# A change to a kernel

A Trainium2 kernel in raw Bass. Each change is traced through the code before it is run; then its result is given, and at the end why.

## The inputs

From the reference program:

~~~python
kernel_name = 'mk_macaron_d1_jaxref_r8_57b42b'
~~~

The reference program's inputs, by name, type and shape:

~~~text
L0_attn_x: float32 [32, 256, 128]
L0_attn_W_qk: float32 [128, 256]
L0_attn_b_qk: float32 [256]
L0_attn_W_v: float32 [128, 256]
L0_attn_b_v: float32 [256]
L0_attn_W_g: float32 [128, 256]
L0_attn_b_g: float32 [256]
L0_attn_W_o: float32 [256, 128]
L0_attn_b_o: float32 [128]
L0_ffn_Wfc_s: float32 [128, 512]
L0_ffn_bfc_s: float32 [512]
L0_ffn_Wproj_s: float32 [512, 128]
L0_ffn_bproj_s: float32 [128]
L0_ffn_Wr: float32 [128, 8]
L0_ffn_Wfc: float32 [8, 128, 512]
L0_ffn_bfc: float32 [8, 512]
L0_ffn_Wproj: float32 [8, 512, 128]
L0_ffn_bproj: float32 [8, 128]
~~~

## The kernel

This version passes the check below. Parts that the changes do not touch are left out, as marked.

~~~python
from contextlib import ExitStack
import numpy as np
import concourse.bass as bass
from concourse import mybir
F32 = mybir.dt.float32
F32R = mybir.dt.float32r
U32 = mybir.dt.uint32
ALU = mybir.AluOpType
ACT = mybir.ActivationFunctionType
AX = mybir.AxisListType
ds = bass.ds
P = 128
SEQ = 256
HEADS, KD, VD = 16, 8, 16
VB = HEADS * VD
HID = 512
NE = 8
EX = NE + 1
TOK = 512
SUB = TOK // P
CH = HID // P
LN_EPS = 1e-5
RMS_EPS = float(np.finfo(np.float32).eps)
DENOM_LO, DENOM_HI = 1.0, 50000.0
H_RING, HL_RING, UP_RING, Y_RING, T_RING = 3, 6, 3, 3, 2
CAUSAL = 3 * P
C_ID, C_IOTA, C_QLOW, C_KLOW, C_END = 0, P, P + NE, P + NE + 1, P + NE + 2
def ffn_phase(nc, m, name, load, store):
    tiles = m["tokens"] // TOK
    ctx = ExitStack()
    with ctx:
        def sb(n, shape, dt=F32):
            return ctx.enter_context(nc.sbuf_tensor(f"{name}_{n}", shape, dt))
        def pb(n):
            return ctx.enter_context(nc.psum_tensor(f"{name}_{n}", [P, 512], F32))
        def sem(n):
            return ctx.enter_context(nc.semaphore(f"{name}_{n}"))
        x, w_hi, w_lo, const = m["x"], m["w_hi"], m["w_lo"], m["const"]
        wr, b_up, b_down = m["wr"], m["b_up"], m["b_down"]
        ident = const[:, C_ID:C_ID + P]
# ... lines 41 to 73 left out
        t_ps = pb("t")
        r_ps = pb("r")
# ... lines 76 to 80 left out
        preset = sem("preset")
# ... lines 82 to 89 left out
        STATS = 2 * SUB
        ROUTER = 7 + 2 * SUB
        block = ctx.enter_context(nc.Block())
        def first(t):
            return isinstance(t, int) and t == 0
        @block.sync
        def _(sp):
            def spread_gates(t):
                sp.wait_ge(gate_t_done, t + 1)
                if not first(t):
                    sp.wait_ge(gates_a, 16 * t)
                    sp.wait_ge(gates_b, 16 * t)
                sp.dma_start(m["gate_dram"], gate_t[0:NE, :]).then_inc(gates_out, 16)
                sp.wait_ge(gates_out, 16 * (t + 1))
                half = NE // 2
                if not first(t):
                    sp.wait_ge(y_taken, EX * (t - 1) + half + 1)
                sp.dma_start(gate_bc[:, 0:half, :], m["gate_dram"][0:half, :].partition_broadcast(P)).then_inc(gates_a, 16)
                if not first(t):
                    sp.wait_ge(y_taken, EX * t)
                sp.dma_start(gate_bc[:, half:, :], m["gate_dram"][half:, :].partition_broadcast(P)).then_inc(gates_b, 16)
            def store_x(t):
                sp.wait_ge(x_updated, t + 1)
                sp.dma_start(m["out_dram"][:, ds(SUB * t, SUB), :], x[:, ds(SUB * t, SUB), :]).then_inc(stored, 16)
            if load:
                sp.dma_start(x[:, 0:SUB, :], m["x_dram"][:, 0:SUB, :]).then_inc(loaded_x0, 16)
                for dst, src in ((const[:], m["const_dram"]), (wr[:], m["wr_dram"]),
                                 (b_up[:], m["b_up_dram"]), (b_down[:], m["b_down_dram"])):
                    sp.dma_start(dst, src).then_inc(loaded_small, 16)
                for e in range(EX):
                    if e >= 2:
                        sp.wait_ge(w_lo_done, e - 1)
                    up, down = m["w_dram"][e]
                    sp.dma_start(stage[e % 2][:, 0:HID], up).then_inc(loaded_w[e], 16)
                    sp.dma_start(stage[e % 2][:, HID:].rearrange("p (c n) -> p c n", c=CH), down)\
                      .then_inc(loaded_w[e], 16)
                    if e == 0:
                        sp.dma_start(x[:, SUB:2 * SUB, :], m["x_dram"][:, SUB:2 * SUB, :]).then_inc(loaded_x1, 16)
                    if e == 2:
                        spread_gates(0)
                sp.dma_start(x[:, 2 * SUB:, :], m["x_dram"][:, 2 * SUB:, :]).then_inc(loaded_x, 16)
            else:
                spread_gates(0)
            def tile(t):
                spread_gates(t + 1)
                if store:
                    store_x(t)
            tile(0)
            with sp.Fori(1, tiles - 1) as t:
                tile(t)
            if store:
                store_x(tiles - 1)
                sp.wait_ge(stored, 16 * tiles)
            sp.wait_ge(gates_out, 16 * tiles)
        @block.tensor
        def _(pe):
            def prep_turn(t):
                pe.wait_ge(xn_done, SUB * (t + 1))
                if not isinstance(t, int) or t > 1:
                    pe.wait_ge(x_updated, t - 1)
                for j in range(SUB):
                    last = pe.transpose(t_ps[:, j * P:(j + 1) * P], xn[:, j, :], ident)
                last.then_inc(xn_turned, 1)
            def prep_logits(t):
                pe.wait_ge(xf_done, t + 1)
                if not first(t):
                    pe.wait_ge(gate_t_done, t)
                for j in range(SUB):
                    last = pe.matmul(r_ps[:, j * NE:(j + 1) * NE], xf[:, j * P:(j + 1) * P], wr[:],
                                     start=True, stop=True)
                last.then_inc(logits_done, 1)
            def prep_gates(t):
                pe.wait_ge(router_step, ROUTER * (t + 1))
                for j in range(SUB):
                    last = pe.transpose(r_ps[0:EX, j * P:(j + 1) * P], gate[:, j, :], ident)
                last.then_inc(gate_turned, 1)
# ... lines 166 to 207 left out
            def is_last(t):
                return isinstance(t, int) and t == tiles - 1
# ... lines 210 to 238 left out
        def _(act):
            def prep_take(t):
                act.wait_ge(xn_turned, t + 1)
                if not first(t):
                    act.wait_ge(xs_done, t)
                    act.wait_ge(logits_done, t)
                act.activation(xf[:], t_ps[:], ACT.Copy).then_inc(xf_done, 1)
            def prep_gates(t):
                act.wait_ge(gate_turned, t + 1)
                if not first(t):
                    act.wait_ge(gates_out, 16 * t)
                    act.wait_ge(down_done, EX * (t - 1) + 1)
                act.activation(gate_t[:], r_ps[0:EX, :], ACT.Copy).then_inc(gate_t_done, 1)
            def split_weights(e):
                act.wait_ge(loaded_w[e], 32)
                act.activation(w_hi[:, e, :], stage[e % 2][:], ACT.Copy).then_inc(w_hi_done, 1)
            def tile(t, prep=True):
                for e in range(EX):
                    if prep:
                        if e == 4:
                            prep_take(t + 1)
                        if e == 7:
                            prep_gates(t + 1)
                    for s in range(2):
                        half = 2 * e + s
                        buf = h[half % H_RING]
                        if not first(t) or half >= H_RING:
                            act.wait_ge(lo_done, 2 * EX * t + half - H_RING + 1)
                        for k in range(2):
                            q = 2 * half + k
                            act.wait_ge(up_done, EX * CH * t + q + 1)
                            act.activation(buf[:, k * TOK:(k + 1) * TOK], up_ps[q % UP_RING][:],
                                           ACT.Gelu_apprx_tanh, bias=b_up[:, CH * e + q % CH:CH * e + q % CH + 1])\
                               .then_inc(gelu_done, 1)
                        act.wait_ge(gelu_done, EX * CH * t + 2 * half + 2)
                        if not first(t) or half >= HL_RING:
                            act.wait_ge(down_done, EX * t + e - HL_RING // 2 + 1)
                        act.activation(h_hi[half % HL_RING][:], buf[:], ACT.Copy).then_inc(hi_done, 1)
                    if load and first(t) and e + 1 < EX:
                        split_weights(e + 1)
            if load:
                split_weights(0)
            prep_take(0)
            prep_gates(0)
            tile(0)
            with act.Fori(1, tiles - 1) as t:
                tile(t)
            tile(tiles - 1, prep=False)
        @block.vector
        def _(dve):
            def prep_stats(t):
                if load:
                    if isinstance(t, int) and t < 2:
                        dve.wait_ge((loaded_x0, loaded_x1)[t], 16)
                    else:
                        dve.wait_ge(loaded_x, 16)
                if not first(t):
                    dve.wait_ge(rstd_done, t)
                    dve.wait_ge(xn_done, SUB * t)
                for j in range(SUB):
                    dve.bn_stats(stats[:, j, :], x[:, ds(SUB * t + j, 1), :].squeeze(1)).then_inc(stats_step, 1)
                dve.wait_ge(stats_step, STATS * t + SUB)
                dve.memset(carrier[:], 0.0)
                for j in range(SUB):
                    dve.bn_aggr(mv[:, j, :], stats[:, j, :]).then_inc(stats_step, 1)
            def prep_normalise(t):
                dve.wait_ge(rstd_done, t + 1)
                dve.wait_ge(stats_step, STATS * (t + 1))
                if not first(t):
                    dve.wait_ge(xn_turned, t)
                for j in range(SUB):
                    dve.tensor_scalar(xn[:, j, :], x[:, ds(SUB * t + j, 1), :].squeeze(1), mv[:, j, 0:1],
                                      rstd[:, j:j + 1], ALU.subtract, ALU.mult).then_inc(xn_done, 1)
            def prep_split(t):
                dve.wait_ge(xf_done, t + 1)
                if not first(t):
                    dve.wait_ge(up_done, EX * CH * t)
                dve.tensor_copy(x_hi[:], xf[:]).then_inc(xs_hi, 1)
                dve.wait_ge(xs_hi, t + 1)
                dve.tensor_tensor(x_lo[:], xf[:], x_hi[:].bitcast(F32), ALU.subtract).then_inc(xs_done, 1)
# ... lines 319 to 353 left out
            def lo(t, half):
                dve.wait_ge(hi_done, 2 * EX * t + half + 1)
                if not first(t) or half >= HL_RING:
                    dve.wait_ge(down_done, EX * t + half // 2 - HL_RING // 2 + 1)
                dve.tensor_tensor(h_lo[half % HL_RING][:], h[half % H_RING][:],
                                  h_hi[half % HL_RING][:].bitcast(F32), ALU.subtract).then_inc(lo_done, 1)
# ... lines 360 to 374 left out
            def update(t):
                dve.wait_ge(acc_turned, t + 1)
                rows = x[:, ds(SUB * t, SUB), :].rearrange("p j c -> p (j c)")
                dve.scalar_tensor_tensor(rows, t_ps[:], 0.5, rows, ALU.mult, ALU.add).then_inc(x_updated, 1)
            def split_weights(e):
                dve.wait_ge(w_hi_done, e + 1)
                dve.tensor_tensor(w_lo[:, e, :], stage[e % 2][:], w_hi[:, e, :].bitcast(F32), ALU.subtract)\
                   .then_inc(w_lo_done, 1)
# ... lines 383 to 425 left out
        def _(pool):
            def prep_rstd(t):
                pool.wait_ge(stats_step, STATS * (t + 1))
                if not first(t):
                    pool.wait_ge(xn_done, SUB * t)
                pool.tensor_tensor(veps[:], mv[:, :, 1], eps[:], ALU.add).then_inc(var_eps, 1)
                pool.wait_ge(var_eps, t + 1)
                pool.tensor_tensor(rstd[:], veps[:], half_neg[:], ALU.pow).then_inc(rstd_done, 1)
            def router_exp(t):
                pool.wait_ge(router_step, ROUTER * t + 2 + 2 * SUB)
                pool.tensor_tensor(egap[:], euler[:], gap[:], ALU.pow).then_inc(egap_done, 1)
            def add(t, e):
                pool.wait_ge(y_taken, EX * t + e + 1)
                if not first(t) or e > 1:
                    pool.wait_ge(acc_added, NE * t + e - 1)
                pool.tensor_tensor(acc[:], acc[:], gated[e % T_RING][:], ALU.add).then_inc(acc_added, 1)
            def tile(t, prep=True):
                for e in range(EX):
                    if e >= 2:
                        add(t, e - 1)
                    elif e == 0 and not first(t):
                        add(t - 1, EX - 1)
                    if prep:
                        if e == 1:
                            prep_rstd(t + 1)
                        if e == 4:
                            router_exp(t + 1)
            pool.wait_ge(preset, 1)
            prep_rstd(0)
            router_exp(0)
            tile(0)
            with pool.Fori(1, tiles - 1) as t:
                tile(t)
            tile(tiles - 1, prep=False)
            add(tiles - 1, EX - 1)
PAIRS = HEADS // 2
QT = 4
S_RING, M_RING, A_RING = 2, 4, 2
def retention_phase(nc, m):
    seqs = m["tokens"] // SEQ
    TB = SEQ // P
    ctx = ExitStack()
    with ctx:
        def sb(n, shape, dt=F32):
            return ctx.enter_context(nc.sbuf_tensor(f"ret_{n}", shape, dt))
        def pb(n, shape):
            return ctx.enter_context(nc.psum_tensor(f"ret_{n}", shape, F32))
        def sem(n):
            return ctx.enter_context(nc.semaphore(f"ret_{n}"))
        x, const = m["x"], m["const"]
        ident = const[:, C_ID:C_ID + P]
        mask = sb("mask", [P, HEADS, CAUSAL])
        wqk_hi = sb("wqk_hi", [P, 2 * QT * P], F32R)
        wqk_lo = sb("wqk_lo", [P, 2 * QT * P], F32R)
# ... lines 480 to 482 left out
        bqk = sb("bqk", [P, 2 * QT])
        bvg = sb("bvg", [P, 2 * VB])
        bo = sb("bo", [P, P])
        f = sb("f", [P, 2 * QT, SEQ])
        qk = [sb(f"qk{i}", [P, 2 * QT, SEQ], F32R) for i in range(2)]
        vg = [sb(f"vg{i}", [P, TB, 2 * VB]) for i in range(2)]
        masked = [sb(f"masked{i}", [P, 2, CAUSAL]) for i in range(M_RING)]
        absed = [sb(f"absed{i}", [P, 2, CAUSAL]) for i in range(A_RING)]
        xn = sb("xn", [P, TB, P])
        x_hi = sb("x_hi", [P, SEQ], F32R)
        x_lo = sb("x_lo", [P, SEQ], F32R)
        stats = sb("stats", [P, TB, 6])
# ... lines 495 to 500 left out
        ones = sb("ones", [P, 1])
        r_sb = sb("r_sb", [P, TB * VB])
        square = sb("square", [P, TB * VB])
        denom = sb("denom", [P, TB * HEADS])
        denom2 = sb("denom2", [P, TB * HEADS])
        ssum = sb("ssum", [P, TB * HEADS])
        power = sb("power", [P, TB * HEADS])
        rms = sb("rms", [P, TB * HEADS])
        gated_t = sb("gated_t", [P, TB * VB])
        s_ps = pb("s", [P, S_RING, 2, 512])
        r_ps = pb("r", [P, TB * VB])
        a_ps = pb("a", [P, 512])
        t_ps = pb("t", [P, 512])
        p_ps = pb("p", [P, 2, SEQ])
        loaded, loaded_mask = sem("loaded"), sem("loaded_mask")
        split_hi, split_lo, preset = sem("split_hi"), sem("split_lo"), sem("preset")
        stats_step, var_eps, rstd_done, xn_done = sem("stats_step"), sem("var_eps"), sem("rstd_done"), sem("xn_done")
        bias_added = sem("bias_added")
        xn_turned, x_hi_done, x_lo_done = sem("xn_turned"), sem("x_hi_done"), sem("x_lo_done")
        projected, f_done, qk_hi, qk_done, vg_done = sem("projected"), sem("f_done"), sem("qk_hi"), sem("qk_done"), sem("vg_done")
        scored, mask_done, abs_done, mixed = sem("scored"), sem("mask_done"), sem("abs_done"), sem("mixed")
        r_taken, square_done = sem("r_taken"), sem("square_done")
        norm_step, rms_done = sem("norm_step"), sem("rms_done")
        gated_turned, gated_t_done, out_done, x_updated = sem("gated_turned"), sem("gated_t_done"), sem("out_done"), sem("x_updated")
        STATS, NORM = 2 * TB, 6
        VG_ITEMS = TB
        ITEMS = QT + VG_ITEMS
        block = ctx.enter_context(nc.Block())
        def first(b):
            return isinstance(b, int) and b == 0
        @block.sync
        def _(sp):
            for dst, src in ((f[:].rearrange("p a b -> p (a b)")[:, 0:2 * QT * P], m["w_qk_dram"]),
                             (vg[0][:, 0, :], m["w_vg_dram"]), (wo[:], m["w_o_dram"]), (bqk[:], m["b_qk_dram"]),
                             (bvg[:], m["b_vg_dram"].partition_broadcast(P)),
                             (bo[:], m["b_o_dram"].partition_broadcast(P))):
                sp.dma_start(dst, src).then_inc(loaded, 16)
            sp.dma_start(mask[:], m["mask_dram"]).then_inc(loaded_mask, 16)
        @block.tensor
        def _(pe):
            def turn(b):
                pe.wait_ge(xn_done, TB * (b + 1))
                if not isinstance(b, int) or b > 2:
                    pe.wait_ge(x_updated, b - 2)
                for j in range(TB):
                    last = pe.transpose(t_ps[:, j * P:(j + 1) * P], xn[:, j, :], ident)
                last.then_inc(xn_turned, 1)
            def project_qk(b, g):
                if g == 0:
                    pe.wait_ge(x_lo_done, b + 1)
                if not first(b) or g:
                    wait_bank(b, g)
                for k in range(2):
                    cols = slice((2 * g + k) * P, (2 * g + k + 1) * P)
                    pe.matmul(p_ps[:, k, :], wqk_hi[:, cols], x_hi[:], start=True, stop=False)
                    pe.matmul(p_ps[:, k, :], wqk_hi[:, cols], x_lo[:], start=False, stop=False)
                    last = pe.matmul(p_ps[:, k, :], wqk_lo[:, cols], x_hi[:], start=False, stop=True)
                last.then_inc(projected, 1)
            def project_vg(b, j):
                wait_bank(b, QT + j)
                out = p_ps[:].rearrange("p a b -> p (a b)")
                hi, lo = x_hi[:, j * P:(j + 1) * P], x_lo[:, j * P:(j + 1) * P]
                pe.matmul(out, hi, wvg_hi[:], start=True, stop=False)
                pe.matmul(out, hi, wvg_lo[:], start=False, stop=False)
                pe.matmul(out, lo, wvg_hi[:], start=False, stop=True).then_inc(projected, 1)
            def wait_bank(b, item):
                if item == 0:
                    pe.wait_ge(vg_done, VG_ITEMS * b)
                elif item <= QT:
                    pe.wait_ge(f_done, 2 * (QT * b + item))
                else:
                    pe.wait_ge(vg_done, VG_ITEMS * b + item - QT)
            def scores(b, par, p):
                pe.wait_ge(qk_done, QT * b + p // 2 + 1)
                if not first(b) or p >= S_RING:
                    pe.wait_ge(mask_done, PAIRS * b + p - S_RING + 1)
                for i in range(2):
                    g, j = (2 * p + i) // 4, (2 * p + i) % 4
# ... lines 579 to 581 left out
                    last = pe.matmul(s_ps[:, p % S_RING, i, SEQ:2 * SEQ], k[:, 0:P], q, start=True, stop=True)
                last.then_inc(scored, 1)
            def mix(b, par, p):
                pe.wait_ge(abs_done, PAIRS * b + p + 1)
                if p == 0:
                    pe.wait_ge(vg_done, VG_ITEMS * (b + 1))
                    if not first(b):
                        pe.wait_ge(square_done, b)
                        pe.wait_ge(norm_step, NORM * (b - 1) + 1)
                for i in range(2):
                    h = 2 * p + i
                    v = [vg[par][:, j, h * VD:(h + 1) * VD] for j in range(TB)]
                    for src, out, w, val in ((masked[p % M_RING], r_ps, VD, v), (absed[p % A_RING], a_ps, 1, (ones[:], ones[:]))):
                        n = VB if w == VD else HEADS
                        o = [out[:, j * n + h * w:j * n + (h + 1) * w] for j in range(TB)]
                        pe.matmul(o[0], src[:, i, P:2 * P], val[0], start=True, stop=True)
                        pe.matmul(o[1], src[:, i, 2 * P:3 * P], val[0], start=True, stop=False)
                        last = pe.matmul(o[1], src[:, i, 0:P], val[1], start=False, stop=True)
                last.then_inc(mixed, 1)
            def turn_gated(b):
                pe.wait_ge(norm_step, NORM * (b + 1))
                if isinstance(b, int) and b >= seqs - 2:
                    pe.wait_ge(x_updated, b)
                else:
                    pe.wait_ge(x_lo_done, b + 3)
                for j in range(TB):
                    for k in range(VB // P):
                        last = pe.transpose(t_ps[:, k * SEQ + j * P:k * SEQ + (j + 1) * P],
                                            r_sb[:, j * VB + k * P:j * VB + (k + 1) * P], ident)
                last.then_inc(gated_turned, 1)
            def project_out(b):
                pe.wait_ge(gated_t_done, b + 1)
                for j in range(TB):
                    for k in range(VB // P):
                        last = pe.matmul(t_ps[:, j * P:(j + 1) * P], gated_t[:, k * SEQ + j * P:k * SEQ + (j + 1) * P],
                                         wo[:, k, :], start=(k == 0), stop=(k == VB // P - 1))
                last.then_inc(out_done, 1)
            def sequence(b, par, prep=True):
                for p in range(PAIRS):
                    scores(b, par, p)
                    if p:
                        mix(b, par, p - 1)
                    elif not first(b):
                        mix(b - 1, 1 - par, PAIRS - 1)
                    if prep:
                        if p == 0:
                            turn(b + 1)
                        elif p <= QT:
                            project_qk(b + 1, p - 1)
                        elif p <= ITEMS:
                            project_vg(b + 1, p - QT - 1)
                    if p == 3 and not first(b):
                        turn_gated(b - 1)
                    if p == 5 and not first(b):
                        project_out(b - 1)
            pe.wait_ge(preset, 2)
            pe.wait_ge(split_lo, 2)
            turn(0)
            for g in range(QT):
# ... lines 641 to 648 left out
            sequence(seqs - 2, 0)
            sequence(seqs - 1, 1, prep=False)
            mix(seqs - 1, 1, PAIRS - 1)
            turn_gated(seqs - 1)
            project_out(seqs - 1)
        @block.scalar
        def _(act):
            def take_x(b):
                act.wait_ge(xn_turned, b + 1)
                if not first(b):
                    act.wait_ge(projected, ITEMS * b)
                act.activation(x_hi[:], t_ps[:, 0:SEQ], ACT.Copy).then_inc(x_hi_done, 1)
            def take_qk(b, g):
                act.wait_ge(projected, ITEMS * b + g + 1)
                if not first(b):
                    act.wait_ge(qk_done, QT * (b - 1) + g + 1)
                for k in range(2):
                    act.activation(f[:, 2 * g + k, :], p_ps[:, k, :], ACT.Identity,
                                   bias=bqk[:, 2 * g + k:2 * g + k + 1]).then_inc(f_done, 1)
            def magnitudes(b, p):
                act.wait_ge(mask_done, PAIRS * b + p + 1)
                if not first(b) or p >= A_RING:
                    act.wait_ge(mixed, PAIRS * b + p - A_RING + 1)
                act.activation(absed[p % A_RING][:], masked[p % M_RING][:], ACT.Abs).then_inc(abs_done, 1)
            def take_r(b):
                act.wait_ge(mixed, PAIRS * (b + 1))
                if not first(b):
                    act.wait_ge(gated_turned, b)
                act.activation(r_sb[:], r_ps[:], ACT.Copy).then_inc(r_taken, 1)
                if not first(b):
                    act.wait_ge(norm_step, NORM * b)
                act.activation(square[:], r_ps[:], ACT.Square).then_inc(square_done, 1)
            def take_gated(b):
                act.wait_ge(gated_turned, b + 1)
                if not first(b):
                    act.wait_ge(out_done, b)
                act.activation(gated_t[:], t_ps[:], ACT.Copy).then_inc(gated_t_done, 1)
            def sequence(b, prep=True):
                for p in range(PAIRS):
                    if p == 1 and not first(b):
                        take_r(b - 1)
                    magnitudes(b, p)
                    if prep:
                        if p == 0:
                            take_x(b + 1)
                        elif p <= QT:
                            take_qk(b + 1, p - 1)
                    if p == 3 and not first(b):
                        take_gated(b - 1)
            act.wait_ge(loaded, 96)
            act.activation(wqk_hi[:], f[:].rearrange("p a b -> p (a b)")[:, 0:2 * QT * P], ACT.Copy).then_inc(split_hi, 1)
            act.activation(wvg_hi[:], vg[0][:, 0, :], ACT.Copy).then_inc(split_hi, 1)
            take_x(0)
            act.wait_ge(split_lo, 2)
            for g in range(QT):
                take_qk(0, g)
            sequence(0)
            sequence(1)
            with act.Fori(1, seqs // 2 - 1) as two:
                sequence(2 * two)
                sequence(2 * two + 1)
            sequence(seqs - 2)
            sequence(seqs - 1, prep=False)
            take_r(seqs - 1)
            take_gated(seqs - 1)
        @block.vector
        def _(dve):
            def prep_stats(b):
                if not first(b):
                    dve.wait_ge(rstd_done, b)
                    dve.wait_ge(xn_done, TB * b)
                for j in range(TB):
                    dve.bn_stats(stats[:, j, :], x[:, ds(TB * b + j, 1), :].squeeze(1)).then_inc(stats_step, 1)
                dve.wait_ge(stats_step, STATS * b + TB)
                dve.memset(carrier[:], 0.0)
                for j in range(TB):
                    dve.bn_aggr(mv[:, j, :], stats[:, j, :]).then_inc(stats_step, 1)
            def prep_normalise(b):
                dve.wait_ge(rstd_done, b + 1)
                dve.wait_ge(stats_step, STATS * (b + 1))
                if not first(b):
                    dve.wait_ge(xn_turned, b)
                for j in range(TB):
                    dve.tensor_scalar(xn[:, j, :], x[:, ds(TB * b + j, 1), :].squeeze(1), mv[:, j, 0:1],
                                      rstd[:, j:j + 1], ALU.subtract, ALU.mult).then_inc(xn_done, 1)
            def split_x(b):
                dve.wait_ge(x_hi_done, b + 1)
                dve.tensor_tensor(x_lo[:], t_ps[:, 0:SEQ], x_hi[:].bitcast(F32), ALU.subtract).then_inc(x_lo_done, 1)
            def split_qk(b, par, g):
                dve.wait_ge(qk_hi, QT * b + g + 1)
                for k in range(2):
                    part = qk[par][:, 2 * g + k, :]
                    low = const[:, C_QLOW + k:C_QLOW + k + 1]
                    last = dve.scalar_tensor_tensor(part, part.bitcast(F32), low, f[:, 2 * g + k, :], ALU.mult, ALU.add)
                last.then_inc(qk_done, 1)
            def take_vg(b, par, j):
                dve.wait_ge(projected, ITEMS * b + QT + j + 1)
                if not first(b) and not (isinstance(b, int) and b < 2):
                    dve.wait_ge(mixed, PAIRS * (b - 1))
                    dve.wait_ge(norm_step, NORM * (b - 1))
                dve.tensor_tensor(vg[par][:, j, :], p_ps[:].rearrange("p a b -> p (a b)"), bvg[:], ALU.add)\
                   .then_inc(vg_done, 1)
            def apply_mask(b, p):
                dve.wait_ge(scored, PAIRS * b + p + 1)
                if not first(b) or p >= M_RING:
                    dve.wait_ge(mixed, PAIRS * b + p - M_RING + 1)
                dve.tensor_tensor(masked[p % M_RING][:], s_ps[:, p % S_RING, :, P:4 * P], mask[:, 2 * p:2 * p + 2, :],
                                  ALU.mult).then_inc(mask_done, 1)
            def norm_denominator(b):
                base = NORM * b
                dve.wait_ge(mixed, PAIRS * (b + 1))
                if not first(b):
                    dve.wait_ge(norm_step, base)
                dve.tensor_scalar(denom[:], a_ps[:, 0:TB * HEADS], DENOM_LO, DENOM_HI, ALU.max, ALU.min).then_inc(norm_step, 1)
                dve.wait_ge(norm_step, base + 1)
                dve.scalar_tensor_tensor(denom2[:], denom[:], RMS_EPS, denom[:], ALU.mult, ALU.mult).then_inc(norm_step, 1)
                dve.wait_ge(square_done, b + 1)
                dve.tensor_reduce(ssum[:], square[:].rearrange("p (h d) -> p h d", d=VD), AX.X, ALU.add).then_inc(norm_step, 1)
                dve.wait_ge(norm_step, base + 3)
                dve.scalar_tensor_tensor(power[:], ssum[:], 1.0 / VD, denom2[:], ALU.mult, ALU.add).then_inc(norm_step, 1)
            def norm_apply(b, par):
                base = NORM * b + 4
                wide = r_sb[:].rearrange("p (h d) -> p h d", d=VD)
                dve.wait_ge(r_taken, b + 1)
                flat = r_sb[:].rearrange("p (j c) -> p j c", j=TB)
                dve.tensor_tensor(flat, flat, vg[par][:, :, VB:2 * VB], ALU.mult).then_inc(norm_step, 1)
                dve.wait_ge(rms_done, b + 1)
                dve.wait_ge(norm_step, base + 1)
                dve.tensor_tensor(wide, wide, rms[:].unsqueeze(2).to_broadcast([P, TB * HEADS, VD]), ALU.mult)\
                   .then_inc(norm_step, 1)
            def update(b):
                dve.wait_ge(out_done, b + 1)
                dve.wait_ge(bias_added, b + 1)
                rows = x[:, ds(TB * b, TB), :].rearrange("p j c -> p (j c)")
                dve.tensor_tensor(rows, t_ps[:, 0:SEQ], rows, ALU.add).then_inc(x_updated, 1)
            def sequence(b, par, prep=True):
                for p in range(PAIRS):
                    apply_mask(b, p)
                    if prep:
                        if p == 0:
                            split_x(b + 1)
                        elif 2 <= p <= QT + 1:
                            split_qk(b + 1, 1 - par, p - 2)
                        if p == 5 or p == 6:
                            take_vg(b + 1, 1 - par, p - 5)
                        if p == 6 and not is_second_last(b):
                            prep_stats(b + 2)
                        if p == 7 and not is_second_last(b):
                            prep_normalise(b + 2)
                    if not first(b):
                        if p == 0:
                            norm_denominator(b - 1)
                        if p == 1:
                            norm_apply(b - 1, 1 - par)
                        if p == 5:
                            update(b - 1)
            def is_second_last(b):
                return isinstance(b, int) and b == seqs - 2
            dve.memset(half_neg[:], -0.5)
            dve.memset(eps[:], LN_EPS).then_inc(preset, 1)
            dve.memset(ones[:], 1.0).then_inc(preset, 1)
            prep_stats(0)
            prep_normalise(0)
            for k, (lo, src, hi) in enumerate(((wqk_lo, f[:].rearrange("p a b -> p (a b)")[:, 0:2 * QT * P], wqk_hi),
                                               (wvg_lo, vg[0][:, 0, :], wvg_hi))):
                dve.wait_ge(split_hi, k + 1)
                dve.tensor_tensor(lo[:], src, hi[:].bitcast(F32), ALU.subtract).then_inc(split_lo, 1)
            dve.wait_ge(split_lo, 2)
            split_x(0)
# ... lines 818 to 828 left out
                sequence(2 * two + 1, 1)
            sequence(seqs - 2, 0)
            sequence(seqs - 1, 1, prep=False)
            norm_denominator(seqs - 1)
            norm_apply(seqs - 1, 1)
            update(seqs - 1)
        @block.gpsimd
        def _(pool):
            def prep_rstd(b):
                pool.wait_ge(stats_step, STATS * (b + 1))
                if not first(b):
                    pool.wait_ge(xn_done, TB * b)
                pool.tensor_tensor(veps[:], mv[:, :, 1], eps[:], ALU.add).then_inc(var_eps, 1)
                pool.wait_ge(var_eps, b + 1)
                pool.tensor_tensor(rstd[:], veps[:], half_neg[:, 0:TB], ALU.pow).then_inc(rstd_done, 1)
            def add_bias(b):
                pool.wait_ge(xn_done, TB * (b + 1))
                rows = x[:, ds(TB * b, TB), :]
                pool.tensor_tensor(rows, rows, bo[:].unsqueeze(1).to_broadcast([P, TB, P]), ALU.add).then_inc(bias_added, 1)
            def qk_high(b, par, g):
                pool.wait_ge(f_done, 2 * (QT * b + g + 1))
                if not isinstance(b, int) or b > 1:
                    pool.wait_ge(scored, PAIRS * (b - 1))
                wide = [P, 2, SEQ]
                pool.tensor_tensor(qk[par][:, 2 * g:2 * g + 2, :], f[:, 2 * g:2 * g + 2, :],
                                   ones[:].unsqueeze(2).to_broadcast(wide), ALU.mult).then_inc(qk_hi, 1)
            def rms_scale(b):
                pool.wait_ge(norm_step, NORM * b + 4)
                pool.tensor_tensor(rms[:], power[:], half_neg[:], ALU.pow).then_inc(rms_done, 1)
            def sequence(b, par, prep=True):
                if not first(b):
                    rms_scale(b - 1)
                if prep:
                    for g in range(QT):
                        qk_high(b + 1, 1 - par, g)
                    if not (isinstance(b, int) and b == seqs - 2):
                        prep_rstd(b + 2)
                        add_bias(b + 2)
            pool.wait_ge(preset, 2)
            prep_rstd(0)
            pool.wait_ge(loaded, 96)
            add_bias(0)
            for g in range(QT):
                qk_high(0, 0, g)
            prep_rstd(1)
            add_bias(1)
            sequence(0, 0)
            sequence(1, 1)
            with pool.Fori(1, seqs // 2 - 1) as two:
                sequence(2 * two, 0)
                sequence(2 * two + 1, 1)
            sequence(seqs - 2, 0)
            sequence(seqs - 1, 1, prep=False)
            rms_scale(seqs - 1)
def build(nc, x, const, mask, w_qk, b_qk, w_vg, b_vg, w_o, b_o, wfc_s, wproj_s, wr, wfc, wproj, b_up, b_down,
# ... lines 884 to 886 left out
    with ctx:
        def sb(n, shape, dt=F32):
            return ctx.enter_context(nc.sbuf_tensor(n, shape, dt))
# ... lines 890 to 910 left out
def decay_mask():
    gamma = np.log(1.0 - 2.0 ** (-5.0 - np.arange(HEADS)))
    at = np.arange(SEQ)
    diff = at[:, None] - at[None, :]
    decay = np.where(diff >= 0, np.exp(gamma[:, None, None] * np.maximum(diff, 0)), 0.0)
    full = (decay / np.sqrt(decay.sum(-1, keepdims=True))).transpose(2, 0, 1)
    blocks = (full[P:, :, P:], full[:P, :, :P], full[:P, :, P:])
    return np.ascontiguousarray(np.concatenate(blocks, axis=2)).astype(np.float32)
def constants():
    c = np.zeros((P, C_END), np.float32)
    c[:, C_ID:C_ID + P] = np.eye(P)
    c[:, C_IOTA:C_IOTA + NE] = np.arange(NE)
    copy = np.arange(P) // KD % 4
    c[:, C_QLOW] = np.where(copy >= 2, -1.0, 0.0)
    c[:, C_KLOW] = np.where(copy % 2 == 1, -1.0, 0.0)
    return c
def kernel(L0_attn_x, L0_attn_W_qk, L0_attn_b_qk, L0_attn_W_v, L0_attn_b_v, L0_attn_W_g, L0_attn_b_g,
# ... lines 928 to 954 left out
    for name, a in arrays.items():
        a = np.ascontiguousarray(a)
        feeds[f"in_{name}"] = a
        args.append(nc.dram_tensor(f"in_{name}", a.shape, mybir.dt.from_np(a.dtype), kind="ExternalInput").ap())
    args.append(nc.dram_tensor("gate_scratch", (NE, TOK), F32).ap())
    args.append(nc.dram_tensor("out", feeds["in_x"].shape, F32, kind="ExternalOutput").ap())
# ... lines 961 to 964 left out
~~~

## The check

Each version is built for the chip and then run in the instruction-level simulator with its race detector on. The run must end, and the outputs must be finite and agree with the reference within bounds. A version can fail by a data race, a semaphore race, a deadlock, NaN or inf, wrong values, a read of memory that it has not written, or a refusal by the build. The simulator fills memory that was never written with NaN and refuses most reads of bytes that still belong to an earlier tile. The race detector takes semaphore waits and drains, with what follows from them, as order. Queue order serves between TensorE's matmuls and transposes, except in the row-tile case below; on another engine it does not order a compute instruction's write after an earlier compute instruction's read, whatever the distance. It also counts as data races, when nothing orders them, two engines on one PSUM bank and 32-partition quadrant, reads included; two matmuls from different row tiles of one tiling mode into one bank and quadrant; and two Pool instructions in which different Q7 cores both read or both write the same 16 partitions, the cores being counted from each operand's start partition. A wait on an engine's compute instruction covers its earlier compute instructions. Most reads of SBUF or PSUM bytes last written under another tensor's name are refused, padding included.

## Change 1, to the kernel above

~~~diff
--- before.py
+++ after.py
@@ -460,7 +460,7 @@
             add(tiles - 1, EX - 1)
 PAIRS = HEADS // 2
 QT = 4
-S_RING, M_RING, A_RING = 2, 4, 2
+S_RING, M_RING, A_RING, F_RING = 2, 2, 2, 2
 def retention_phase(nc, m):
     seqs = m["tokens"] // SEQ
     TB = SEQ // P
@@ -483,11 +483,15 @@
         bqk = sb("bqk", [P, 2 * QT])
         bvg = sb("bvg", [P, 2 * VB])
         bo = sb("bo", [P, P])
-        f = sb("f", [P, 2 * QT, SEQ])
+        f = sb("f", [P, F_RING, 2, SEQ])
         qk = [sb(f"qk{i}", [P, 2 * QT, SEQ], F32R) for i in range(2)]
         vg = [sb(f"vg{i}", [P, TB, 2 * VB]) for i in range(2)]
         masked = [sb(f"masked{i}", [P, 2, CAUSAL]) for i in range(M_RING)]
         absed = [sb(f"absed{i}", [P, 2, CAUSAL]) for i in range(A_RING)]
+        abs_hi = [sb(f"abs_hi{i}", [P, 2, CAUSAL], F32R) for i in range(A_RING)]
+        abs_lo = [sb(f"abs_lo{i}", [P, 2, CAUSAL], F32R) for i in range(A_RING)]
+        pick = sb("pick", [P, P + HEADS - 1], F32R)
+        sums = sb("sums", [HEADS, CAUSAL])
         xn = sb("xn", [P, TB, P])
         x_hi = sb("x_hi", [P, SEQ], F32R)
         x_lo = sb("x_lo", [P, SEQ], F32R)
@@ -506,7 +510,7 @@
         ssum = sb("ssum", [P, TB * HEADS])
         power = sb("power", [P, TB * HEADS])
         rms = sb("rms", [P, TB * HEADS])
-        gated_t = sb("gated_t", [P, TB * VB])
+        gated_t = square
         s_ps = pb("s", [P, S_RING, 2, 512])
         r_ps = pb("r", [P, TB * VB])
         a_ps = pb("a", [P, 512])
@@ -518,7 +522,9 @@
         bias_added = sem("bias_added")
         xn_turned, x_hi_done, x_lo_done = sem("xn_turned"), sem("x_hi_done"), sem("x_lo_done")
         projected, f_done, qk_hi, qk_done, vg_done = sem("projected"), sem("f_done"), sem("qk_hi"), sem("qk_done"), sem("vg_done")
-        scored, mask_done, abs_done, mixed = sem("scored"), sem("mask_done"), sem("abs_done"), sem("mixed")
+        scored, mask_done, mixed = sem("scored"), sem("mask_done"), sem("mixed")
+        abs_done, abs_hi_done, abs_lo_done, summed = sem("abs_done"), sem("abs_hi_done"), sem("abs_lo_done"), sem("summed")
+        sums_taken, sums_turned = sem("sums_taken"), sem("sums_turned")
         r_taken, square_done = sem("r_taken"), sem("square_done")
         norm_step, rms_done = sem("norm_step"), sem("rms_done")
         gated_turned, gated_t_done, out_done, x_updated = sem("gated_turned"), sem("gated_t_done"), sem("out_done"), sem("x_updated")
@@ -530,7 +536,7 @@
             return isinstance(b, int) and b == 0
         @block.sync
         def _(sp):
-            for dst, src in ((f[:].rearrange("p a b -> p (a b)")[:, 0:2 * QT * P], m["w_qk_dram"]),
+            for dst, src in ((f[:].rearrange("p r k s -> p (r k s)"), m["w_qk_dram"]),
                              (vg[0][:, 0, :], m["w_vg_dram"]), (wo[:], m["w_o_dram"]), (bqk[:], m["b_qk_dram"]),
                              (bvg[:], m["b_vg_dram"].partition_broadcast(P)),
                              (bo[:], m["b_o_dram"].partition_broadcast(P))):
@@ -582,28 +588,43 @@
                     last = pe.matmul(s_ps[:, p % S_RING, i, SEQ:2 * SEQ], k[:, 0:P], q, start=True, stop=True)
                 last.then_inc(scored, 1)
             def mix(b, par, p):
-                pe.wait_ge(abs_done, PAIRS * b + p + 1)
+                pe.wait_ge(mask_done, PAIRS * b + p + 1)
                 if p == 0:
                     pe.wait_ge(vg_done, VG_ITEMS * (b + 1))
                     if not first(b):
                         pe.wait_ge(square_done, b)
-                        pe.wait_ge(norm_step, NORM * (b - 1) + 1)
                 for i in range(2):
                     h = 2 * p + i
-                    v = [vg[par][:, j, h * VD:(h + 1) * VD] for j in range(TB)]
-                    for src, out, w, val in ((masked[p % M_RING], r_ps, VD, v), (absed[p % A_RING], a_ps, 1, (ones[:], ones[:]))):
-                        n = VB if w == VD else HEADS
-                        o = [out[:, j * n + h * w:j * n + (h + 1) * w] for j in range(TB)]
-                        pe.matmul(o[0], src[:, i, P:2 * P], val[0], start=True, stop=True)
-                        pe.matmul(o[1], src[:, i, 2 * P:3 * P], val[0], start=True, stop=False)
-                        last = pe.matmul(o[1], src[:, i, 0:P], val[1], start=False, stop=True)
+                    v0, v1 = (vg[par][:, j, h * VD:(h + 1) * VD] for j in range(TB))
+                    o0, o1 = (r_ps[:, j * VB + h * VD:j * VB + (h + 1) * VD] for j in range(TB))
+                    src = masked[p % M_RING]
+                    pe.matmul(o0, src[:, i, P:2 * P], v0, start=True, stop=True)
+                    pe.matmul(o1, src[:, i, 2 * P:3 * P], v0, start=True, stop=False)
+                    last = pe.matmul(o1, src[:, i, 0:P], v1, start=False, stop=True)
                 last.then_inc(mixed, 1)
-            def turn_gated(b):
-                pe.wait_ge(norm_step, NORM * (b + 1))
+            def add_up(b, p):
+                pe.wait_ge(abs_lo_done, PAIRS * b + p + 1)
+                if p == 0 and not first(b):
+                    pe.wait_ge(sums_taken, b)
+                for i in range(2):
+                    h = 2 * p + i
+                    one = pick[:, HEADS - 1 - h:HEADS - 1 - h + P]
+                    out = a_ps[:, 0:CAUSAL]
+                    pe.matmul(out, one, abs_hi[p % A_RING][:, i, :], start=(h == 0), stop=False)
+                    last = pe.matmul(out, one, abs_lo[p % A_RING][:, i, :], start=False, stop=(h == HEADS - 1))
+                last.then_inc(summed, 1)
+            def turn_sums(b):
+                pe.wait_ge(sums_taken, b + 1)
                 if isinstance(b, int) and b >= seqs - 2:
                     pe.wait_ge(x_updated, b)
                 else:
                     pe.wait_ge(x_lo_done, b + 3)
+                one = ident[0:HEADS, 0:HEADS]
+                pe.matmul(t_ps[:, 0:HEADS], sums[:, P:2 * P], one, start=True, stop=True)
+                pe.matmul(t_ps[:, HEADS:2 * HEADS], sums[:, 2 * P:3 * P], one, start=True, stop=False)
+                pe.matmul(t_ps[:, HEADS:2 * HEADS], sums[:, 0:P], one, start=False, stop=True).then_inc(sums_turned, 1)
+            def turn_gated(b):
+                pe.wait_ge(norm_step, NORM * (b + 1))
                 for j in range(TB):
                     for k in range(VB // P):
                         last = pe.transpose(t_ps[:, k * SEQ + j * P:k * SEQ + (j + 1) * P],
@@ -623,6 +644,10 @@
                         mix(b, par, p - 1)
                     elif not first(b):
                         mix(b - 1, 1 - par, PAIRS - 1)
+                    if p >= 2:
+                        add_up(b, p - 2)
+                    elif not first(b):
+                        add_up(b - 1, PAIRS - 2 + p)
                     if prep:
                         if p == 0:
                             turn(b + 1)
@@ -630,11 +655,14 @@
                             project_qk(b + 1, p - 1)
                         elif p <= ITEMS:
                             project_vg(b + 1, p - QT - 1)
-                    if p == 3 and not first(b):
-                        turn_gated(b - 1)
-                    if p == 5 and not first(b):
-                        project_out(b - 1)
-            pe.wait_ge(preset, 2)
+                    if not first(b):
+                        if p == 2:
+                            turn_sums(b - 1)
+                        if p == 5:
+                            turn_gated(b - 1)
+                        if p == 7:
+                            project_out(b - 1)
+            pe.wait_ge(preset, 3)
             pe.wait_ge(split_lo, 2)
             turn(0)
             for g in range(QT):
@@ -649,6 +677,9 @@
             sequence(seqs - 2, 0)
             sequence(seqs - 1, 1, prep=False)
             mix(seqs - 1, 1, PAIRS - 1)
+            add_up(seqs - 1, PAIRS - 2)
+            add_up(seqs - 1, PAIRS - 1)
+            turn_sums(seqs - 1)
             turn_gated(seqs - 1)
             project_out(seqs - 1)
         @block.scalar
@@ -660,43 +691,52 @@
                 act.activation(x_hi[:], t_ps[:, 0:SEQ], ACT.Copy).then_inc(x_hi_done, 1)
             def take_qk(b, g):
                 act.wait_ge(projected, ITEMS * b + g + 1)
-                if not first(b):
-                    act.wait_ge(qk_done, QT * (b - 1) + g + 1)
+                if not first(b) or g >= F_RING:
+                    act.wait_ge(qk_done, QT * b + g - F_RING + 1)
                 for k in range(2):
-                    act.activation(f[:, 2 * g + k, :], p_ps[:, k, :], ACT.Identity,
+                    act.activation(f[:, g % F_RING, k, :], p_ps[:, k, :], ACT.Identity,
                                    bias=bqk[:, 2 * g + k:2 * g + k + 1]).then_inc(f_done, 1)
             def magnitudes(b, p):
                 act.wait_ge(mask_done, PAIRS * b + p + 1)
                 if not first(b) or p >= A_RING:
-                    act.wait_ge(mixed, PAIRS * b + p - A_RING + 1)
+                    act.wait_ge(abs_lo_done, PAIRS * b + p - A_RING + 1)
                 act.activation(absed[p % A_RING][:], masked[p % M_RING][:], ACT.Abs).then_inc(abs_done, 1)
+                act.wait_ge(abs_done, PAIRS * b + p + 1)
+                if not first(b) or p >= A_RING:
+                    act.wait_ge(summed, PAIRS * b + p - A_RING + 1)
+                act.activation(abs_hi[p % A_RING][:], absed[p % A_RING][:], ACT.Copy).then_inc(abs_hi_done, 1)
             def take_r(b):
                 act.wait_ge(mixed, PAIRS * (b + 1))
                 if not first(b):
                     act.wait_ge(gated_turned, b)
                 act.activation(r_sb[:], r_ps[:], ACT.Copy).then_inc(r_taken, 1)
                 if not first(b):
-                    act.wait_ge(norm_step, NORM * b)
+                    act.wait_ge(out_done, b)
                 act.activation(square[:], r_ps[:], ACT.Square).then_inc(square_done, 1)
+            def take_sums(b):
+                act.wait_ge(summed, PAIRS * (b + 1))
+                if not first(b):
+                    act.wait_ge(sums_turned, b)
+                act.activation(sums[:], a_ps[0:HEADS, 0:CAUSAL], ACT.Copy).then_inc(sums_taken, 1)
             def take_gated(b):
                 act.wait_ge(gated_turned, b + 1)
-                if not first(b):
-                    act.wait_ge(out_done, b)
                 act.activation(gated_t[:], t_ps[:], ACT.Copy).then_inc(gated_t_done, 1)
             def sequence(b, prep=True):
                 for p in range(PAIRS):
-                    if p == 1 and not first(b):
+                    if p == 2 and not first(b):
+                        take_sums(b - 1)
+                    magnitudes(b, p)
+                    if p == 0 and not first(b):
                         take_r(b - 1)
-                    magnitudes(b, p)
                     if prep:
                         if p == 0:
                             take_x(b + 1)
                         elif p <= QT:
                             take_qk(b + 1, p - 1)
-                    if p == 3 and not first(b):
+                    if p == 5 and not first(b):
                         take_gated(b - 1)
             act.wait_ge(loaded, 96)
-            act.activation(wqk_hi[:], f[:].rearrange("p a b -> p (a b)")[:, 0:2 * QT * P], ACT.Copy).then_inc(split_hi, 1)
+            act.activation(wqk_hi[:], f[:].rearrange("p r k s -> p (r k s)"), ACT.Copy).then_inc(split_hi, 1)
             act.activation(wvg_hi[:], vg[0][:, 0, :], ACT.Copy).then_inc(split_hi, 1)
             take_x(0)
             act.wait_ge(split_lo, 2)
@@ -710,6 +750,7 @@
             sequence(seqs - 2)
             sequence(seqs - 1, prep=False)
             take_r(seqs - 1)
+            take_sums(seqs - 1)
             take_gated(seqs - 1)
         @block.vector
         def _(dve):
@@ -739,7 +780,7 @@
                 for k in range(2):
                     part = qk[par][:, 2 * g + k, :]
                     low = const[:, C_QLOW + k:C_QLOW + k + 1]
-                    last = dve.scalar_tensor_tensor(part, part.bitcast(F32), low, f[:, 2 * g + k, :], ALU.mult, ALU.add)
+                    last = dve.scalar_tensor_tensor(part, part.bitcast(F32), low, f[:, g % F_RING, k, :], ALU.mult, ALU.add)
                 last.then_inc(qk_done, 1)
             def take_vg(b, par, j):
                 dve.wait_ge(projected, ITEMS * b + QT + j + 1)
@@ -752,14 +793,21 @@
                 dve.wait_ge(scored, PAIRS * b + p + 1)
                 if not first(b) or p >= M_RING:
                     dve.wait_ge(mixed, PAIRS * b + p - M_RING + 1)
+                    dve.wait_ge(abs_done, PAIRS * b + p - M_RING + 1)
                 dve.tensor_tensor(masked[p % M_RING][:], s_ps[:, p % S_RING, :, P:4 * P], mask[:, 2 * p:2 * p + 2, :],
                                   ALU.mult).then_inc(mask_done, 1)
+            def abs_low(b, p):
+                dve.wait_ge(abs_hi_done, PAIRS * b + p + 1)
+                if not first(b) or p >= A_RING:
+                    dve.wait_ge(summed, PAIRS * b + p - A_RING + 1)
+                dve.tensor_tensor(abs_lo[p % A_RING][:], absed[p % A_RING][:], abs_hi[p % A_RING][:].bitcast(F32),
+                                  ALU.subtract).then_inc(abs_lo_done, 1)
             def norm_denominator(b):
                 base = NORM * b
-                dve.wait_ge(mixed, PAIRS * (b + 1))
+                dve.wait_ge(sums_turned, b + 1)
                 if not first(b):
                     dve.wait_ge(norm_step, base)
-                dve.tensor_scalar(denom[:], a_ps[:, 0:TB * HEADS], DENOM_LO, DENOM_HI, ALU.max, ALU.min).then_inc(norm_step, 1)
+                dve.tensor_scalar(denom[:], t_ps[:, 0:TB * HEADS], DENOM_LO, DENOM_HI, ALU.max, ALU.min).then_inc(norm_step, 1)
                 dve.wait_ge(norm_step, base + 1)
                 dve.scalar_tensor_tensor(denom2[:], denom[:], RMS_EPS, denom[:], ALU.mult, ALU.mult).then_inc(norm_step, 1)
                 dve.wait_ge(square_done, b + 1)
@@ -784,6 +832,10 @@
             def sequence(b, par, prep=True):
                 for p in range(PAIRS):
                     apply_mask(b, p)
+                    if p:
+                        abs_low(b, p - 1)
+                    elif not first(b):
+                        abs_low(b - 1, PAIRS - 1)
                     if prep:
                         if p == 0:
                             split_x(b + 1)
@@ -796,20 +848,23 @@
                         if p == 7 and not is_second_last(b):
                             prep_normalise(b + 2)
                     if not first(b):
-                        if p == 0:
+                        if p == 3:
                             norm_denominator(b - 1)
-                        if p == 1:
+                        if p == 4:
                             norm_apply(b - 1, 1 - par)
-                        if p == 5:
+                        if p == 7:
                             update(b - 1)
             def is_second_last(b):
                 return isinstance(b, int) and b == seqs - 2
             dve.memset(half_neg[:], -0.5)
             dve.memset(eps[:], LN_EPS).then_inc(preset, 1)
+            dve.memset(pick[:].bitcast(F32), 0.0).then_inc(preset, 1)
+            dve.wait_ge(preset, 2)
+            dve.memset(pick[:, HEADS - 1:HEADS].bitcast(F32), 1.0)
             dve.memset(ones[:], 1.0).then_inc(preset, 1)
             prep_stats(0)
             prep_normalise(0)
-            for k, (lo, src, hi) in enumerate(((wqk_lo, f[:].rearrange("p a b -> p (a b)")[:, 0:2 * QT * P], wqk_hi),
+            for k, (lo, src, hi) in enumerate(((wqk_lo, f[:].rearrange("p r k s -> p (r k s)"), wqk_hi),
                                                (wvg_lo, vg[0][:, 0, :], wvg_hi))):
                 dve.wait_ge(split_hi, k + 1)
                 dve.tensor_tensor(lo[:], src, hi[:].bitcast(F32), ALU.subtract).then_inc(split_lo, 1)
@@ -829,6 +884,7 @@
                 sequence(2 * two + 1, 1)
             sequence(seqs - 2, 0)
             sequence(seqs - 1, 1, prep=False)
+            abs_low(seqs - 1, PAIRS - 1)
             norm_denominator(seqs - 1)
             norm_apply(seqs - 1, 1)
             update(seqs - 1)
@@ -850,7 +906,7 @@
                 if not isinstance(b, int) or b > 1:
                     pool.wait_ge(scored, PAIRS * (b - 1))
                 wide = [P, 2, SEQ]
-                pool.tensor_tensor(qk[par][:, 2 * g:2 * g + 2, :], f[:, 2 * g:2 * g + 2, :],
+                pool.tensor_tensor(qk[par][:, 2 * g:2 * g + 2, :], f[:, g % F_RING, :, :],
                                    ones[:].unsqueeze(2).to_broadcast(wide), ALU.mult).then_inc(qk_hi, 1)
             def rms_scale(b):
                 pool.wait_ge(norm_step, NORM * b + 4)
@@ -864,7 +920,7 @@
                     if not (isinstance(b, int) and b == seqs - 2):
                         prep_rstd(b + 2)
                         add_bias(b + 2)
-            pool.wait_ge(preset, 2)
+            pool.wait_ge(preset, 3)
             prep_rstd(0)
             pool.wait_ge(loaded, 96)
             add_bias(0)
~~~

### Trace

1. The diff, hunk by hunk.
 - Rings: `M_RING` goes 4 to 2 and `F_RING = 2` is new.
 - SBUF: `f` becomes `[P, 2, 2, SEQ]`. `abs_hi`, `abs_lo`, `pick` and `sums` are new, and `gated_t` aliases `square`.
 - Semaphores: `abs_hi_done`, `abs_lo_done`, `summed`, `sums_taken` and `sums_turned` are new.
 - Sync: the `w_qk_dram` load targets the reshaped `f`.
 - TensorE: `mix` keeps only the `r_ps` matmuls. `add_up` accumulates `a_ps[:, 0:384]`, and `turn_sums` writes `t_ps[:, 0:32]`. `turn_gated` moves to p == 5 and `project_out` to p == 7.
 - ScalarE: `take_qk` uses ring slots, `magnitudes` also writes `abs_hi`, `take_sums` is new, `take_r` and `take_gated` move.
 - VectorE: `abs_low` is new. `norm_denominator` moves from p == 0 to 3, `norm_apply` from 1 to 4, `update` from 5 to 7. The `pick` memsets are new.
 - Pool: the `f` index in `qk_high` and `preset` 3. The order inside its `sequence` is untouched.

2. Shapes and start-up. `f` holds 2*2*256 = 1024 elements per partition, and the weights need 2*QT*P = 1024, so the load fits. `pick` has 143 columns with the one at column 15. The slice from `HEADS - 1 - h` puts it at column h, and its last column is 15 + 127 = 142, in bounds. The zero memset makes `preset` 2, `dve.wait_ge(preset, 2)` orders the overlapping one-column memset, and `ones` makes 3. TensorE and Pool wait for 3, which covers the earlier column write. No read precedes a write here.

3. SBUF growth. The four `abs_hi`/`abs_lo` tiles add 12288 bytes, `pick` 572, `sums` 1536: 14396. Freed are 4096 from `f`, 6144 from `masked` and 2048 from `gated_t`: 12288. Net growth is about 2108 bytes per partition, and the total cannot be formed because allocations in `build` are left out.

4. Could `add_up` lose its partial sums? It uses bank `a_ps` alone, `start=(h == 0)`, so only head 0 clears the bits, as the Trainium skill's PSUM page requires of one accumulation group per bank. `take_sums` waits `summed` 8*(b+1), and the next group waits `sums_taken`. The rows read, 0:16, hold the column sums of heads 0 to 15. Closed.

5. Is the `t_ps` bank shared without order? `turn_sums(b-1)` runs in sequence b and waits `x_lo_done` b+2, which covers `split_x(b+1)`, the last reader of the x transpose. `norm_denominator` waits `sums_turned`, and `turn_gated` waits `norm_step` 6*(b+1), after that read. `gated_turned`, `gated_t_done` and `out_done` order the steps through `update`, and the `x_updated` wait in `turn` orders the next x transpose behind that read. Where b >= seqs-2 the wait is on `x_updated`, which follows the last update. No two engines meet on the bank unordered.

6. Does the alias `gated_t = square` race? `take_gated` waits `gated_turned`, which TensorE reaches after all six `norm_step` increments, so the reduction of `square` is over. `take_r` writes `square` after `out_done` b, so `project_out` has read `gated_t`. Ordered.

7. Rings in sequence 0. `apply_mask(0,2)` waits `mixed` 1 and `abs_done` 1, from `mix(0,0)` at TensorE p == 1 and `magnitudes(0,0)`. `abs_low(0,p-1)` waits `abs_hi_done` p, set one trip earlier. `take_qk(1,2)` waits `qk_done` 5, from `split_qk(1,0)` at VectorE p == 2, whose `qk_hi` 5 Pool sets in its sequence 0 with no `rms_scale` ahead of it (`if not first(b)`). Sequence 0 gets through.

8. Sequence 1, VectorE. At p == 0: `apply_mask`, `abs_low(0,7)`, `split_x(2)`. At p == 1: `apply_mask`, `abs_low(1,0)`. At p == 2: `apply_mask`, `abs_low(1,1)`, then `split_qk(2, 0, 0)`, which begins `dve.wait_ge(qk_hi, QT * b + g + 1)` = 9. Only at p == 3, after `split_qk(2, 0, 1)`, comes `norm_denominator(0)`. The question is whether Pool can supply `qk_hi` 9 before that.

9. Sequence 1, Pool. `qk_hi` is incremented only in `qk_high`: four in the prologue, four in `sequence(0)`, total 8. The ninth is `qk_high(2, 0, 0)` in `sequence(1)`, but that function starts with `if not first(b): rms_scale(b - 1)`. `rms_scale(0)` begins `pool.wait_ge(norm_step, NORM * b + 4)` = 4. Pool's stream is in order, so `qk_high(2, ...)` cannot start first.

10. Who raises `norm_step` to 4? The four increments are in `norm_denominator(0)`; the other two are in `norm_apply(0)`, still later on VectorE. All stand behind `split_qk(2, 0, 0)` on the same in-order queue. So VectorE waits for `qk_hi` 9 from Pool, and Pool waits for `norm_step` 4 from VectorE. Neither wait has another source. Formerly `norm_denominator(b - 1)` at p == 0 preceded the first `split_qk`, so the cycle is created by the move to p == 3.

11. Could `prep` be false there? Sequence 1 is called with prep on in the printed Pool code (`sequence(1, 1)`), and ScalarE does the same. On VectorE the call falls in left-out lines 818 to 828, but TensorE and ScalarE prepare sequence 2 there and the printed `sequence(2 * two + 1, 1)` has the same cycle inside the loop. The stop does not depend on timing.

12. Other engines behind the stop. With `split_qk(2,0)` stuck at `qk_done` 8, ScalarE's `take_qk(2,2)` waits for 9, and TensorE runs out of `mask_done`. Everything then halts, with no earlier race or unwritten read met in steps 2 to 7.

13. Forecast: a deadlock in sequence 1, certain on every schedule, between `rms_scale(0)` on Pool and `split_qk(2, 0, 0)` on VectorE. Space is the only open alternative, with small growth, and it ranks well below.

Verdict before the run: it deadlocks (chance of passing: 3 in 100).

### Result

The version deadlocked.

~~~text
DeadlockException: Deadlock detected!
simulate(): machine quiescent with 43 timeline(s) still parked — deadlock:
  core 0 I-2897: parked on SemWait { wait: SyncWait { sync_type: semaphore, id: 161, ant_name: Some("ret_mask_done"), wait_mode: sem_ge_imm, wait_value: Some(12), wait_reg: None }, receive_overhead_ns: 29 }
  core 0 I-4031: parked on SemWait { wait: SyncWait { sync_type: semaphore, id: 161, ant_name: Some("ret_mask_done"), wait_mode: sem_ge_imm, wait_value: Some(12), wait_reg: None }, receive_overhead_ns: 4 }
  core 0 I-4619: parked on SemWait { wait: SyncWait { sync_type: semaphore, id: 157, ant_name: Some("ret_qk_hi"), wait_mode: sem_ge_imm, wait_value: Some(9), wait_reg: None }, receive_overhead_ns: 7 }
[cut]
~~~

## Trying a fix

Steps 8 to 10 found it: the message shows `ret_qk_hi` waiting for 9, the wait of `split_qk(2, 0, 0)`. The two `ret_mask_done` waits for 12 are the followers, `mix(1, 1, 3)` and `magnitudes(1, 3)`; Pool's `norm_step` wait falls in the cut. Pool must issue `qk_high` before `rms_scale`.

~~~diff
--- before.py
+++ after.py
@@ -913,9 +913,10 @@
                 pool.tensor_tensor(rms[:], power[:], half_neg[:], ALU.pow).then_inc(rms_done, 1)
             def sequence(b, par, prep=True):
+                if prep:
+                    for g in range(QT):
+                        qk_high(b + 1, 1 - par, g)
                 if not first(b):
                     rms_scale(b - 1)
                 if prep:
-                    for g in range(QT):
-                        qk_high(b + 1, 1 - par, g)
                     if not (isinstance(b, int) and b == seqs - 2):
                         prep_rstd(b + 2)
~~~

`qk_high(b + 1, 1 - par, 3)` needs only `f_done` from ScalarE's p == 4, whose ring wait is met by `split_qk` at VectorE's p == 3. So all four precede `norm_apply` at p == 4, which then gets `rms_done`. `rms_scale` stays ahead of `prep_rstd(b + 2)`, which needs statistics from p == 6. No count or byte changes. The remaining risk is a race or numerical fault in the new sums, first reached now; the printed waits appear to order them. Chance of passing: 87 in 100.

The patched version passed the check.

The run confirms the cure; the patched version was not run on a chip. "must issue" is too wide: by the printed waits only g 0 and 1 need to go ahead of `rms_scale`, or likely `norm_denominator` ahead of VectorE's `split_qk` at p == 2 would do. "all four precede `norm_apply`" holds only for the multiply after its `rms_done` wait: its first multiply is not ordered after `qk_high` g 3. "needs only `f_done`" omits `scored`. "first reached now" is false: `turn_sums(0)` precedes `mix(1, 1, 3)`.

## Why change 1 failed

The rule comes from the code: each engine issues its queue in order, so when two engines each block on a wait whose only increment stands behind the other's wait, neither is ever met. In the passing kernel `norm_denominator` at p == 0 came before the first `split_qk`, so Pool could wait for it ahead of `qk_high`.

A chip would hang too (not run): the Trainium skill's page on debugging hangs lists unsatisfiable semaphore waits as a cause.

The trace in hindsight. The forecast was right, and by the real cause: steps 8 to 10 decided it.

One detail is false in step 12: "ScalarE's `take_qk(2,2)` waits for 9". ScalarE never gets there; at p == 3 it calls `magnitudes(1, 3)` first, which is parked in the message.

Step 11 rested partly on left-out lines: TensorE's call for sequence 1 is not printed, nor VectorE's. The `ret_qk_hi` 9 settles that preparation was on there. The build reached simulation, so step 3's open space total is settled as well. The patched version passed, so the check found no second fault behind the stop, in line with steps 4 to 6.

To carry over. When a block moves later in one engine's in-order loop, list the semaphores it raises, find which engine waits on them first, and check that nothing the mover now waits for earlier stands behind that wait.
